# A change to a kernel

A Trainium2 kernel in Tile for eight cores. Each change is traced through the code before it is run; then its result is given, and at the end why.

## The inputs

From the reference program:

~~~python
kernel_name = 'mk_seq_preln_d1_jaxref_r4_3eaa76'
~~~

The reference program's inputs, by name, type and shape, before any split over the cores:

~~~text
L0_attn_x: bfloat16 [8, 1024, 256]
L0_attn_Win0: bfloat16 [768, 256]
L0_attn_bin0: bfloat16 [768]
L0_attn_Wout0: bfloat16 [256, 256]
L0_attn_bout0: bfloat16 [256]
L0_attn_Win1: bfloat16 [768, 256]
L0_attn_bin1: bfloat16 [768]
L0_attn_Wout1: bfloat16 [256, 256]
L0_attn_bout1: bfloat16 [256]
L0_attn_Win2: bfloat16 [768, 256]
L0_attn_bin2: bfloat16 [768]
L0_attn_Wout2: bfloat16 [256, 256]
L0_attn_bout2: bfloat16 [256]
L0_ffn_routing_W: bfloat16 [8, 256]
L0_ffn_expert_bias: bfloat16 [8]
L0_ffn_sW1: bfloat16 [256, 128]
L0_ffn_sb1: bfloat16 [128]
L0_ffn_sW2: bfloat16 [128, 256]
L0_ffn_sb2: bfloat16 [256]
L0_ffn_rW1: bfloat16 [8, 256, 128]
L0_ffn_rb1: bfloat16 [8, 128]
L0_ffn_rW2: bfloat16 [8, 128, 256]
L0_ffn_rb2: bfloat16 [8, 256]
~~~

## The kernel

This version passes the check below. Parts that the changes do not touch are left out, as marked.

~~~python
# ... lines 1 to 3 stand in the diff
from concourse.masks import make_identity
DT = mybir.dt
BF, F16, F32, FR = DT.bfloat16, DT.float16, DT.float32, DT.float32r
A = mybir.AluOpType
AF = mybir.ActivationFunctionType
AX = mybir.AxisListType
SCALE = 1.0 / (32.0 ** 0.5)
EPS = 1e-5
NMM, NS = 4, 2
# ... lines 13 to 94 stand in the diff
    out = outs[0]
    every = nc.dram_tensor("every_rows", [8, 8, 128, 256], BF)
    from contextlib import ExitStack
    es = ExitStack()
    with es:
        cst = es.enter_context(tc.tile_pool(name="cst", bufs=1))
        wrk = es.enter_context(tc.tile_pool(name="wrk", bufs=2))
        ldes = ExitStack()
        pmm = es.enter_context(tc.tile_pool(name="pmm", bufs=NMM, space=bass.MemoryType.PSUM))
        pS = es.enter_context(tc.tile_pool(name="pS", bufs=NS, space=bass.MemoryType.PSUM))
        ld = ldes.enter_context(tc.tile_pool(name="ld", bufs=1))
        def mmt(shape, dt=F32):
            return pmm.tile(shape, dt, tag="mm", name="mm")
        nc.scalar.preload_act_table_set("natural_log_exp_and_others")
        xt = cst.tile([128, 8, 256], BF, name="xt")
        xr = x[0].rearrange("(t p) d -> p t d", p=128)
        nc.sync.dma_start(out=xt[:, 0:4], in_=xr[:, 0:4])
        wn = []
        for l in range(3):
            w = ld.tile([128, 6, 256], BF, name=f"wn{l}")
            (nc.scalar if l == 0 else nc.sync).dma_start(
                out=w[:], in_=ins[f"L0_attn_Win{l}"][:, :].rearrange("(n p) m -> p n m", p=128))
            wo = ld.tile([128, 2, 256], BF, name=f"won{l}")
            nc.sync.dma_start(
                out=wo[:], in_=ins[f"L0_attn_Wout{l}"][:, :].rearrange("(n p) m -> p n m", p=128))
            wn.append((w, wo))
        brow = ld.tile([33, 128], BF, name="brow")
        for l in range(3):
            nc.sync.dma_start(out=brow[6 * l:6 * l + 6], in_=ins[f"L0_attn_bin{l}"][:].rearrange("(r c) -> r c", c=128))
            nc.sync.dma_start(out=brow[18 + 2 * l:20 + 2 * l], in_=ins[f"L0_attn_bout{l}"][:].rearrange("(r c) -> r c", c=128))
        nc.sync.dma_start(out=brow[24:25], in_=ins["L0_ffn_sb1"][:].rearrange("(r c) -> r c", c=128))
        nc.sync.dma_start(out=brow[25:33], in_=ins["L0_ffn_rb1"][:, :])
        bo2row = cst.tile([1, 256], BF, name="bo2row")
        nc.sync.dma_start(out=bo2row[:], in_=ins["L0_attn_bout2"][:].rearrange("(r c) -> r c", r=1))
        nc.sync.dma_start(out=xt[:, 4:8], in_=xr[:, 4:8])
        rwn = ld.tile([8, 256], BF, name="rwn")
        nc.sync.dma_start(out=rwn[:], in_=ins["L0_ffn_routing_W"][:, :])
        ebb = cst.tile([128, 8], BF, name="ebb")
        nc.sync.dma_start(out=ebb[:], in_=ins["L0_ffn_expert_bias"][:].rearrange("(r c) -> r c", r=1).broadcast_to([128, 8]))
        idf = cst.tile([128, 128], F32, name="idf")
        make_identity(nc, idf[:])
        idb = cst.tile([128, 128], BF, name="idb")
        nc.vector.tensor_copy(idb[:], idf[:])
        ones_b = cst.tile([128, 128], BF, name="ones_b")
        nc.vector.memset(ones_b[:], 1.0)
        ones_f = cst.tile([128, 32], F32, name="ones_f")
        nc.vector.memset(ones_f[:], 1.0)
        ones_h = cst.tile([128, 32], F16, name="ones_h")
        nc.vector.memset(ones_h[:], 1.0)
        epst = cst.tile([128, 1], F32, name="epst")
        nc.vector.memset(epst[:], EPS)
        tiny = cst.tile([128, 1], F32, name="tiny")
        nc.vector.memset(tiny[:], 1e-35)
        sel = cst.tile([8, 8, 128], BF, name="sel")
        nc.vector.tensor_copy(sel[:], idb[0:8, 0:8].unsqueeze(2).broadcast_to([8, 8, 128]))
        shp = []
        for g in range(2):
            s = cst.tile([128, 4, 4, 32], BF, name=f"shp{g}")
            nc.vector.memset(s[:], 0.0)
            shp.append(s)
        xTh = cst.tile([128, 2, 512], FR, tag="curh1", name="xTh")
        xTl = cst.tile([128, 2, 512], FR, tag="curl1", name="xTl")
        mv = cst.tile([128, 4, 2], F32, name="mv")
        for t in range(4):
            st = wrk.tile([128, 6], F32, name="st")
            nc.vector.bn_stats(st[:], xt[:, t])
            nc.vector.bn_aggr(mv[:, t], st[:])
        rstd = cst.tile([128, 4], F32, name="rstd")
        mh = cst.tile([128, 4], F32, name="mh")
        nc.vector.memset(mh[:], -0.5)
# ... lines 165 to 173 stand in the diff
                nc.tensor.transpose(ps[:, 128 * t:128 * t + 128], xn[:, t, 128 * m:128 * m + 128], idf[:])
            nc.scalar.copy(xTh[:, m], ps[:])
            nc.vector.tensor_tensor(xTl[:, m], ps[:], xTh[:, m].bitcast(F32), A.subtract)
        bT = cst.tile([128, 33], F32, name="bT")
        wT, woT, bo = [None] * 3, [None] * 3, [None] * 2
        psb = mmt([128, 64], BF)
        nc.tensor.transpose(psb[:, 0:33], brow[:], idb[0:33, 0:33])
        nc.vector.tensor_copy(bT[:], psb[:, 0:33])
        def prep_win(l):
            w, _ = wn[l]
            t_ = (ld if l == 0 else cst).tile([128, 2, 768], FR, name=f"wT{l}")
            wT[l] = t_
            def half(m):
                ps = mmt([128, 1024], BF)
                for n in range(6):
                    nc.tensor.transpose(ps[:, 128 * n:128 * n + 128], w[:, n, 128 * m:128 * m + 128], idb[:])
                (nc.vector.tensor_copy if m else nc.scalar.copy)(t_[:, m], ps[:, 0:768])
            return [lambda m=m: half(m) for m in range(2)]
        def prep_wout(l):
            _, wo = wn[l]
            to = cst.tile([128, 2, 256], FR, name=f"woT{l}")
            woT[l] = to
            def go():
                ps = mmt([128, 1024], BF)
                for m in range(2):
                    for n in range(2):
                        nc.tensor.transpose(ps[:, 256 * m + 128 * n:256 * m + 128 * n + 128],
                                            wo[:, n, 128 * m:128 * m + 128], idb[:])
                nc.vector.tensor_copy(to[:], ps[:, 0:512])
            def bias():
                bv = cst.tile([128, 2, 2], FR, name=f"bv{l}")
                nc.vector.tensor_copy(bv[:], bT[:, 6 * l + 4:6 * l + 6].unsqueeze(2).broadcast_to([128, 2, 2]))
                b_ = cst.tile([128, 2], F32, name=f"boe{l}")
                ps = mmt([128, 2, 2])
                for n in range(2):
                    for m in range(2):
                        nc.tensor.matmul(ps[:, n], lhsT=to[:, m, 128 * n:128 * n + 128], rhs=bv[:, m], start=m == 0, stop=m == 1)
                nc.vector.tensor_tensor(b_[:], ps[:, :, 0], bT[:, 18 + 2 * l:20 + 2 * l], A.add)
                bo[l] = b_
            def bias2():
                bv2 = ld.tile([128, 2, 128], FR, name="bv2")
                nc.vector.tensor_copy(bv2[:], bT[:, 16:18].unsqueeze(2).broadcast_to([128, 2, 128]))
                ps = mmt([128, 256])
                for m in range(2):
                    nc.tensor.matmul(ps[:], lhsT=bv2[:, m], rhs=to[:, m], start=m == 0, stop=False)
                nc.tensor.matmul(ps[:], lhsT=ones_b[0:1, :], rhs=bo2row[:], start=False, stop=True)
                nc.vector.tensor_copy(bo2[:], ps[:])
                psr = mmt([128, 64], BF)
# ... lines 222 to 224 left out
            return [go, bias if l < 2 else bias2]
        bo2 = cst.tile([128, 256], F32, name="bo2")
        rwT = cst.tile([128, 2, 8], BF, name="rwT")
        def split(hi, lo, ps, bias=None):
            if bias is None:
                nc.scalar.copy(hi, ps)
                nc.vector.tensor_tensor(lo, ps, hi.bitcast(F32), A.subtract)
            else:
                nc.scalar.activation(hi, ps, AF.Identity, bias=bias)
                nc.vector.scalar_tensor_tensor(lo, ps, bias, hi.bitcast(F32), A.add, A.subtract)
        geo = [
            dict(C=128, S=64, rows=512, blocks=[(0, 512)], vbase=[64 * c for c in range(7)], sb=[(0, 4), (4, 7)]),
            dict(C=256, S=192, rows=832, blocks=[(0, 512), (512, 320)],
                 vbase=[192 * c + 128 * t for c in range(4) for t in range(2)], sb=[(0, 2), (2, 4)]),
            dict(C=512, S=448, rows=960, blocks=[(0, 512), (512, 448)],
                 vbase=[448 * c + 128 * t for c in range(2) for t in range(4)], sb=[(0, 1), (1, 2)]),
        ]
        L = []
        for l in range(3):
            R = geo[l]["rows"]
            QK = F32 if l == 0 else FR
            nv = len(geo[l]["vbase"])
            d = dict(geo[l])
            d["qh"] = cst.tile([128, 2, R], QK, tag=f"qh{l % 2}", name="qh")
            d["kh"] = cst.tile([128, 2, R], QK, tag=f"kh{l % 2}", name="kh")
            if l:
                d["ql"] = cst.tile([128, 2, R], FR, tag=f"ql{l % 2}", name="ql")
                d["kl"] = cst.tile([128, 2, R], FR, tag=f"kl{l % 2}", name="kl")
            d["V"] = cst.tile([128, nv, 256], F32 if l == 0 else BF, tag=f"V{l % 2}", name="V")
            if l == 1:
                d["Vl"] = cst.tile([128, nv, 256], BF, tag="Vl", name="Vl")
            d["cur"] = (xTh, xTl) if l == 0 else tuple(
                cst.tile([128, 2, 1024], FR, tag=f"cur{x_}{l - 1}", name="cur") for x_ in "hl")
            L.append(d)
        def qkv_items(l, bi):
            d = L[l]
            b0, bn = d["blocks"][bi]
            curs = d["cur"]
            def qk(n):
                ps = mmt([128, 512])
                i = 0
                for cur in curs:
                    for m in range(2):
                        nc.tensor.matmul(ps[:, 0:bn], lhsT=wT[l][:, m, 128 * n:128 * n + 128],
                                         rhs=cur[:, m, b0:b0 + bn], start=i == 0, stop=i == 3)
                        i += 1
                g = n % 2
                bias = bT[:, 6 * l + n:6 * l + n + 1] if n < 2 else None
                nm = "q" if n < 2 else "k"
                hi = d[nm + "h"][:, g, b0:b0 + bn]
                if l == 0:
                    if bias is not None:
                        nc.vector.tensor_scalar(hi, ps[:, 0:bn], bias, None, A.add)
# ... lines 278 to 284 stand in the diff
                    vb = d["vbase"][vi]
                    i = 0
                    for cur in curs:
                        for m in range(2):
                            nc.tensor.matmul(ps[:, x_], lhsT=cur[:, m, vb:vb + 128], rhs=wT[l][:, m, 512:768],
                                             start=i == 0, stop=i == 3)
                            i += 1
                nn = len(vis)
                vs = d["V"][:, vis[0]:vis[0] + nn]
                nc.scalar.copy(vs, ps[:, 0:nn])
                if l == 1:
                    nc.vector.tensor_tensor(d["Vl"][:, vis[0]:vis[0] + nn], ps[:, 0:nn], vs, A.subtract)
            vl = [vi for vi, vb in enumerate(d["vbase"]) if (vb + 128 <= b0 + bn) and (bi == 0 or vb + 128 > b0)]
            its = [lambda n=n: qk(n) for n in (0, 2, 1, 3)]
            for i in range(0, len(vl), 2):
                its.append(lambda v=vl[i:i + 2]: vv(v))
            return its
        units = [(l, s, g) for l in range(3) for s in range(2) for g in range(2)]
        US = {}
        def ugeo(u):
            l, s, g = u
            d = L[l]
            c0, c1 = d["sb"][s]
            chs = list(range(c0, c1))
            return l, s, g, d, chs, d["C"], d["S"], len(chs) * d["C"], d["C"] // 128
        def p1_items(u):
            l, s, g, d, chs, C, S, W, nkt = ugeo(u)
            st = US[u] = {}
            qh, kh = d["qh"], d["kh"]
            c0 = chs[0]
            if l == 0:
                us = [[(c - c0, 128 * (c - c0), S * c, S * c) for c in chs]]
            elif l == 1:
                us = [[(2 * (c - c0) + t, 256 * t, S * c + 128 * t, S * c) for t in range(2)] for c in chs]
            else:
                us = [[(t, 0, S * c0 + 128 * t, S * c0)] for t in range(4)]
            def go(un, p):
                if "mx" not in st:
                    st["mx"] = wrk.tile([128, 4, 4], F32, name="mx")
                tiles = [mmt([128, 512]) for _ in range(2)]
                for ui, (qt, col, q0, k0) in enumerate(un):
                    for hh in range(2):
                        r = slice(64 * p + 32 * hh, 64 * p + 32 * hh + 32)
                        nc.tensor.matmul(tiles[hh][:, col:col + C], lhsT=qh[r, g, q0:q0 + 128],
                                         rhs=kh[r, g, k0:k0 + C], start=ui == 0, stop=ui == len(un) - 1)
                q0 = un[0][0]
                for hh in range(2):
                    nc.vector.tensor_reduce(
                        st["mx"][:, q0:q0 + len(un), 2 * p + hh],
                        tiles[hh][:, 0:len(un) * C].rearrange("q (t k) -> q t k", k=C),
                        axis=AX.X, op=A.max, negate=True)
            return [lambda un=un, p=p: go(un, p) for un in us for p in range(2)]
        def shiftA(u):
            l, s, g, d, chs, C, S, W, nkt = ugeo(u)
            st = US[u]
            nqt = W // 128
            sh, mx = shp[g], st["mx"]
            nc.vector.tensor_copy(sh[:, 0:nqt, :, 0], mx[:, 0:nqt])
            nc.vector.tensor_tensor(sh[:, 0:nqt, :, 1], mx[:, 0:nqt], sh[:, 0:nqt, :, 0], A.subtract)
        def shiftB(u):
            l, s, g, d, chs, C, S, W, nkt = ugeo(u)
            st = US[u]
            nqt = W // 128
            sh = shp[g]
            pt = mmt([128, 512], BF)
            for t in range(nqt):
                nc.tensor.transpose(pt[:, 128 * t:128 * t + 128], sh[:, t].rearrange("p h r -> p (h r)"), idb[:])
            shT = st["shT"] = wrk.tile([128, 512], BF, name="shT")
            nc.vector.tensor_copy(shT[:, 0:W], pt[:, 0:W])
        def p2(u, kt):
            l, s, g, d, chs, C, S, W, nkt = ugeo(u)
            st = US[u]
            P = st["P", kt] = (ld.tile([128, 4, 512], F32, tag="P0", name="P", bufs=2) if l == 0
                               else wrk.tile([128, 4, 512], [F32, F16, BF][l], tag="P", name="P", bufs=5))
            ps = [pS.tile([128, 2, 512], F32, tag="S", name="S2") for _ in range(2)]
            terms = [(d["kh"], d["qh"])] if l == 0 else [(d["kh"], d["qh"]), (d["kh"], d["ql"]), (d["kl"], d["qh"])]
            for ti, (ka, qa) in enumerate(terms):
                for ci, c in enumerate(chs):
                    for j in range(4):
                        r = slice(32 * j, 32 * j + 32)
                        nc.tensor.matmul(ps[j // 2][:, j % 2, C * ci:C * ci + C],
                                         lhsT=ka[r, g, S * c + 128 * kt:S * c + 128 * kt + 128],
                                         rhs=qa[r, g, S * c:S * c + C],
                                         start=ti == 0 and ci == 0, stop=False)
            for j in range(4):
                r = slice(32 * j, 32 * j + 32)
                nc.tensor.matmul(ps[j // 2][:, j % 2, 0:W], lhsT=ones_b[r, :], rhs=st["shT"][r, 0:W], start=False, stop=True)
            for p in range(2):
                nc.scalar.activation(P[:, 2 * p:2 * p + 2, 0:W], ps[p][:, :, 0:W], AF.Exp, scale=SCALE)
        def pv(u, hf):
            l, s, g, d, chs, C, S, W, nkt = ugeo(u)
            st = US[u]
            if hf == 0:
                st["oh"] = wrk.tile([128, 512], FR, tag=f"oh{g}", name="oh", bufs=1)
                st["O"] = (st["oh"],)
                if l < 2:
                    st["ol"] = wrk.tile([128, 512], FR, tag=f"ol{g}", name="ol", bufs=1)
                    st["O"] = (st["oh"], st["ol"])
            q0, q1 = 256 * hf, min(256 * hf + 256, W)
            w = q1 - q0
            cs = [(max(q0, C * ci), min(q1, C * ci + C), c) for ci, c in enumerate(chs) if C * ci < q1 and C * ci + C > q0]
            acc = mmt([128, 512])
            ones = [ones_f, ones_h, ones_b][l]
            vs = [d["V"], d["Vl"]] if l == 1 else [d["V"]]
            for kt in range(nkt):
                P = st["P", kt]
                for j in range(4):
                    nc.tensor.matmul(acc[32 * j:32 * j + 32, 256:256 + w], lhsT=ones[:, 0:32], rhs=P[:, j, q0:q1],
                                     start=kt == 0, stop=False, tile_position=(0, 32 * j))
                for vi_, Vx in enumerate(vs):
                    for ci, (x0, x1_, c) in enumerate(cs):
                        for j in range(4):
                            nc.tensor.matmul(acc[32 * j:32 * j + 32, x0 - q0:x1_ - q0],
                                             lhsT=Vx[:, (c * nkt + kt), 128 * g + 32 * j:128 * g + 32 * j + 32],
                                             rhs=P[:, j, x0:x1_], start=False,
                                             stop=kt == nkt - 1 and vi_ == len(vs) - 1 and ci == len(cs) - 1,
                                             tile_position=(0, 32 * j))
            rinv = wrk.tile([128, 256], F32, name="rinv")
            nc.scalar.activation(rinv[:, 0:w], acc[:, 256:256 + w], AF.Ln)
            nc.scalar.activation(rinv[:, 0:w], rinv[:, 0:w], AF.Exp, scale=-1.0)
            oh = st["oh"][:, q0:q1]
            if l < 2:
                of = wrk.tile([128, 256], F32, name="of")
                nc.vector.tensor_tensor(of[:, 0:w], acc[:, 0:w], rinv[:, 0:w], A.mult)
                nc.gpsimd.tensor_copy(oh, of[:, 0:w])
                nc.gpsimd.tensor_tensor(st["ol"][:, q0:q1], of[:, 0:w], oh.bitcast(F32), A.subtract)
            else:
                nc.vector.tensor_tensor(oh, acc[:, 0:w], rinv[:, 0:w], A.mult)
        def outproj_items(l, s):
            W = ugeo((l, s, 0))[7]
            nh, nl = L[l + 1]["cur"]
            def go(n):
                On = [US[l, s, g]["O"] for g in range(2)]
                ps = mmt([128, 512])
                i = 0
                for ti in range(2):
                    for m in range(2):
                        nc.tensor.matmul(ps[:, 0:W], lhsT=woT[l][:, m, 128 * n:128 * n + 128],
                                         rhs=On[m][ti][:, 0:W], start=i == 0, stop=i == 3)
                        i += 1
# ... lines 425 to 435 stand in the diff
            ps = mmt([128, 256])
            for m in range(2):
                nc.tensor.matmul(ps[:], lhsT=On[m][0][:, 128 * t:128 * t + 128], rhs=woT[2][:, m],
                                 start=m == 0, stop=m == 1)
            xb = ffn.tile([128, 256], F32, name="xb")
            nc.gpsimd.tensor_tensor(xb[:], xt[:, 4 * si + t], bo2[:], A.add)
            nc.vector.tensor_tensor(x1[:, t], ps[:], xb[:], A.add)
            st = ffn.tile([128, 6], F32, name="st2")
            m2 = ffn.tile([128, 2], F32, name="m2")
            nc.vector.bn_stats(st[:], x1[:, t])
            nc.vector.bn_aggr(m2[:], st[:])
            r2 = ffn.tile([128, 1], F32, name="r2")
            nc.scalar.activation(r2[:], m2[:, 1:2], AF.Ln, bias=epst[:])
            nc.scalar.activation(r2[:], r2[:], AF.Exp, scale=-0.5)
            hb = ffn.tile([128, 256], BF, name="hb")
# ... lines 451 to 462 stand in the diff
                for m in range(2):
                    nc.tensor.matmul(lg[:, t], lhsT=hT[:, m, 128 * t:128 * t + 128], rhs=rwT[:, m], start=m == 0, stop=m == 1)
            lo_ = ffn.tile([128, 4, 8], F32, name="lo_")
            nc.vector.tensor_tensor(lo_[:], lg[:], ebb[:].unsqueeze(1).broadcast_to([128, 4, 8]), A.add)
            top = ffn.tile([128, 4, 8], F32, name="top")
            for t in range(4):
                nc.vector.max(top[:, t], lo_[:, t])
            ab = ffn.tile([128, 4, 8], F32, name="ab")
            nc.scalar.activation(ab[:], lo_[:], AF.Abs)
            nc.scalar.activation(ab[:], ab[:], AF.Exp, scale=-1.0)
            nc.scalar.activation(ab[:], ab[:], AF.Ln, bias=1.0)
            sp = ffn.tile([128, 4, 8], F32, name="sp")
            nc.vector.scalar_tensor_tensor(sp[:], lo_[:], 0.0, ab[:], A.max, A.add)
            nc.scalar.activation(sp[:], sp[:], AF.Ln, bias=tiny[:])
            nc.scalar.activation(sp[:], sp[:], AF.Exp, scale=0.5)
            mk = ffn.tile([128, 4, 8], F32, name="mk")
            nc.vector.tensor_tensor(mk[:], lo_[:], top[:, :, 1:2].broadcast_to([128, 4, 8]), A.is_ge)
            cc = FS["cc"] = ffn.tile([128, 4, 16], BF, name="cc")
# ... lines 481 to 491 stand in the diff
            H = FS["H"]
            ps = mmt([128, 512])
# ... lines 494 to 507 stand in the diff
            nc.tensor.matmul(ps[:], lhsT=FS["cT"][:, ts_], rhs=b2[:], start=True, stop=False)
            for e in range(9):
                nc.tensor.matmul(ps[:], lhsT=H[:, e, ts_], rhs=w2[:, e], start=False, stop=e == 8)
            nc.vector.tensor_tensor(yo[:, t], ps[:], x1[:, t], A.add)
            pc_ = 4 * si + t
            inc = cc_.remote_dma_broadcast_einops(every[pc_], yo[:, t], remote_sem=cc_.sems[pc_], repeat="R p f -> S R p f")
            cc_.wait_inc(cc_.sems[pc_], inc, acquire=[every[pc_]])
            nc.sync.dma_start(out=out[:, 128 * pc_:128 * pc_ + 128, :], in_=every[pc_])
        cc_ = es.enter_context(tc.collective(replica_groups=[list(range(8))], shared_outs=[every[i] for i in range(8)], sems=8))
        ENG = mybir.EngineType
        with tc.manual_schedule(engines={ENG.PE, ENG.Activation}):
            G = Sched()
            def closeld():
                nonlocal ffn, w1, w2, b2
                ldes.close()
                ffn = es.enter_context(tc.tile_pool(name="ffn", bufs=2, reuse_waits="tile"))
                w1 = ffn.tile([128, 9, 2, 128], BF, name="w1", bufs=1)
                nc.sync.dma_start(out=w1[:, 0], in_=ins["L0_ffn_sW1"][:, :].rearrange("(m p) h -> p m h", p=128))
                nc.sync.dma_start(out=w1[:, 1:9], in_=ins["L0_ffn_rW1"][:, :, :].rearrange("e (m p) h -> p e m h", p=128))
                w2 = ffn.tile([128, 9, 256], BF, name="w2", bufs=1)
                nc.sync.dma_start(out=w2[:, 0], in_=ins["L0_ffn_sW2"][:, :])
                nc.sync.dma_start(out=w2[:, 1:9], in_=ins["L0_ffn_rW2"][:, :, :].rearrange("e h d -> h e d"))
                b2 = ffn.tile([9, 256], BF, name="b2", bufs=1)
# ... lines 531 to 543 stand in the diff
                    if l:
                        base += [("op", l - 1, bi, n) for n in range(2)]
# ... lines 546 to 554 stand in the diff
                nkt = geo[l]["C"] // 128
                blks = range(min(s_ + 1, len(geo[l]["blocks"])))
                qk = [("qkv", l, b_, 2 * g + i) for b_ in blks for i in range(2)]
                vv = [("qkv", l, b_, i) for b_ in blks for i in range(4, 8) if ("qkv", l, b_, i) in G.items]
# ... lines 559 to 609 stand in the diff
~~~

## The check

Each version is built for the chip and then run in the instruction-level simulator with its race detector on. The run must end, and the outputs must be finite and agree with the reference within bounds. A version can fail by a data race, a semaphore race, a deadlock, NaN or inf, wrong values, a read of memory that it has not written, or a refusal by the build. The simulator fills memory that was never written with NaN and refuses most reads of bytes that still belong to an earlier tile. Tile gives a tile its slot at its first write; tiles of one tag take their slots in the order in which the code first writes them, while other ready work may be reordered; a deadlock over slots is found when the kernel is built.

## Change 1, to the kernel above

~~~diff
--- before.py
+++ after.py
@@ -1,3 +1,4 @@
+import random
 import concourse.bass as bass
 import concourse.tile as tile
 from concourse import mybir
@@ -13,82 +14,131 @@
 def input_shard_spec():
     return {"L0_attn_x": (("core_a", "core_b", "hbm"), None, None)}
 class Sched:
+    TICK, ENTRY = 3.413, 3060.0
     def __init__(self):
         self.items = {}
-    def add(self, name, fn, deps, ph, mm=(), S=(), take=(), free=(), free_at=None):
-        self.items[name] = dict(name=name, fn=fn, deps=list(deps), ph=ph, mm=list(mm), S=list(S), take=list(take),
-                                free=list(free), free_at=free_at, idx=len(self.items))
+    def add(self, name, fn, deps, ph, mm=(), S=(), take=(), free=(), free_at=None, w=1.0, tbl=None, unlock=False):
+        self.items[name] = dict(name=name, fn=fn, deps=list(deps), ph=ph, take=list(take), need=[("mm", p) for p in mm] + [("S", p) for p in S]
+                                + [(r, tok) for r, tok in take], free=list(free), free_at=free_at, idx=len(self.items),
+                                w=w, tbl=tbl, unlock=unlock)
     def rings(self, **kw):
-        self.R = {k: [0.0] * n for k, n in kw.items()}
-        self.ptr = {k: 0 for k in kw}
-    def run(self):
+        self.size = kw
+    def levels(self):
         its = self.items
         succ = {k: [] for k in its}
         for k, it in its.items():
             for d in it["deps"]:
                 succ[d].append(k)
+        self.succ = succ
         lvl = {}
         def level(k):
             if k not in lvl:
-                lvl[k] = sum(p[1] + 0.1 for p in its[k]["ph"]) + max([level(x) for x in succ[k]], default=0.0)
+                lvl[k] = sum(p[1] * (1.3 if p[0] == "PE" else 1.0) + 0.15 for p in its[k]["ph"]) + max([level(x) for x in succ[k]], default=0.0)
             return lvl[k]
         for k in its:
             level(k)
+        return lvl
+    def plan(self, lvl, tol, bucket):
+        its, succ = self.items, self.succ
+        R = {k: [0.0] * n for k, n in self.size.items()}
+        ptr = {k: 0 for k in R}
         free = dict(PE=0.0, ACT=0.0, DVE=0.0, POOL=0.0, SP=0.0)
-        done, owner, left = {}, {}, dict(its)
-        def slots(it):
-            need = [("mm", ph) for ph in it["mm"]] + [("S", ph) for ph in it["S"]] + [(r, tok) for r, tok in it["take"]]
-            used, t, out = {}, 0.0, []
-            for r, what in need:
-                o = used.get(r, 0)
-                used[r] = o + 1
-                if o >= len(self.R[r]):
+        cols = {}
+        done, owner, order, when = {}, {}, [], {}
+        lock = None
+        nd = {k: len(it["deps"]) for k, it in its.items()}
+        rdy_t = {k: 0.0 for k in its}
+        avail = {k for k, n in nd.items() if n == 0}
+        def pe(t, dur, w):
+            while dur > 1e-9:
+                i = int(t / self.TICK)
+                sp = 1.0 if cols.get(i - 1, 0.0) >= self.ENTRY else 0.5
+                step = min(dur / sp, (i + 1) * self.TICK - t + 1e-6)
+                cols[i] = cols.get(i, 0.0) + step * sp * 2400 * w
+                dur -= step * sp
+                t += step
+            return t
+        while avail:
+            best = None
+            for k in avail:
+                it = its[k]
+                if lock is not None and it["tbl"] is not None and it["tbl"] != lock:
                     continue
-                i = (self.ptr[r] + o) % len(self.R[r])
-                if self.R[r][i] is None:
-                    return None, None
-                t = max(t, self.R[r][i])
-                out.append((r, i, what))
-            return t, out
-        order = []
-        while left:
-            best = None
-            for k, it in left.items():
-                if any(d not in done for d in it["deps"]):
-                    continue
-                t, sl = slots(it)
-                if t is None:
-                    continue
-                rdy = max([t] + [done[d] + 0.1 for d in it["deps"]])
-                stall = max(0.0, rdy - free["PE"])
-                key = (round(stall / 0.15) if stall > 0.1 else 0, -lvl[k], it["idx"])
-                if best is None or key < best[0]:
-                    best = (key, k, rdy, sl)
-            assert best, list(left)[:10]
-            _, k, rdy, sl = best
-            it = left.pop(k)
-            t, ends = rdy, []
+                t, used, sl = rdy_t[k], {}, []
+                for r, what in it["need"]:
+                    o = used.get(r, 0)
+                    used[r] = o + 1
+                    n = self.size[r]
+                    if o >= n:
+                        continue
+                    i = (ptr[r] + o) % n
+                    v = R[r][i]
+                    if v is None:
+                        break
+                    t = max(t, v)
+                    sl.append((r, i, what))
+                else:
+                    stall = max(0.0, t - free["PE"])
+                    key = (int((stall - tol) / bucket) + 1 if stall > tol else 0, -lvl[k], it["idx"])
+                    if best is None or key < best[0]:
+                        best = (key, k, t, sl, used)
+            if best is None:
+                return None
+            _, k, t, sl, used = best
+            it = its[k]
+            avail.discard(k)
+            ends, pv = [], None
             for e, dur in it["ph"]:
-                t = max(t, free[e]) + dur
+                if pv is not None:
+                    t += 0.3 if e == "PE" else 0.2 if pv == "PE" else 0.12
+                t = max(t, free[e])
+                if e == "PE":
+                    when.setdefault(k, t)
+                    t = pe(t, dur, it["w"])
+                else:
+                    t += dur
                 free[e] = t
                 ends.append(t)
-                t += 0.08
-            done[k] = ends[-1]
+                pv = e
+            done[k] = t
+            if it["tbl"] not in (None, "exp"):
+                lock = it["tbl"]
+            if it["unlock"]:
+                lock = None
             for r, i, what in sl:
                 if r in ("mm", "S"):
-                    self.R[r][i] = ends[what] + 0.08
+                    R[r][i] = ends[what] + 0.3
                 else:
-                    self.R[r][i] = None
+                    R[r][i] = None
                     owner[what] = (r, i)
-            for r, n in (("mm", len(it["mm"])), ("S", len(it["S"]))) + tuple((r, 1) for r, _ in it["take"]):
-                self.ptr[r] = (self.ptr[r] + n) % len(self.R[r])
+            for r, n in used.items():
+                ptr[r] = (ptr[r] + n) % self.size[r]
             for tok in it["free"]:
                 if tok in owner:
                     r, i = owner[tok]
-                    self.R[r][i] = ends[it["free_at"] if it["free_at"] is not None else -1]
+                    R[r][i] = ends[it["free_at"] if it["free_at"] is not None else -1] + 0.1
             order.append(k)
-            it["fn"]()
-        self.order, self.end = order, max(free.values())
+            for x in succ[k]:
+                nd[x] -= 1
+                rdy_t[x] = max(rdy_t[x], t + 0.3)
+                if nd[x] == 0:
+                    avail.add(x)
+        if len(order) < len(its):
+            return None
+        return max(free.values()), order, when
+    def run(self, tries=120):
+        rng = random.Random(7)
+        lvl = self.levels()
+        best = None
+        for i in range(tries):
+            amp = 0.0 if i < 6 else rng.choice([2.0, 5.0, 10.0])
+            lv = {k: v + amp * rng.random() for k, v in lvl.items()}
+            p = self.plan(lv, rng.choice([0.05, 0.15, 0.3]) if i else 0.1, rng.choice([0.15, 0.4, 1.0]) if i else 0.15)
+            if p and (best is None or p[0] < best[0]):
+                best = p
+        self.best = best
+        for k in best[1]:
+            self.items[k]["fn"]()
 def kernel(tc, ins, outs):
     nc = tc.nc
     x = ins["L0_attn_x"]
@@ -165,9 +215,9 @@
         ve = cst.tile([128, 4], F32, name="ve")
         nc.vector.tensor_scalar(ve[:], mv[:, :, 1], EPS, None, A.add)
         nc.gpsimd.tensor_tensor(rstd[:], ve[:], mh[:], A.pow)
-        xn = ld.tile([128, 4, 256], F32, name="xn")
+        xn = ld.tile([128, 4, 512], F32, tag="P0", name="xn", bufs=2)
         for t in range(4):
-            nc.vector.tensor_scalar(xn[:, t], xt[:, t], mv[:, t, 0:1], rstd[:, t:t + 1], A.subtract, A.mult)
+            nc.vector.tensor_scalar(xn[:, t, 0:256], xt[:, t], mv[:, t, 0:1], rstd[:, t:t + 1], A.subtract, A.mult)
         for m in range(2):
             ps = mmt([128, 512])
             for t in range(4):
@@ -278,7 +328,13 @@
                     else:
                         nc.scalar.copy(hi, ps[:, 0:bn])
                 else:
-                    split(hi, d[nm + "l"][:, g, b0:b0 + bn], ps[:, 0:bn], bias)
+                    full = wrk.tile([128, 512], F32, name="full")
+                    if bias is not None:
+                        nc.scalar.activation(full[:, 0:bn], ps[:, 0:bn], AF.Identity, bias=bias)
+                    else:
+                        nc.scalar.copy(full[:, 0:bn], ps[:, 0:bn])
+                    nc.gpsimd.tensor_copy(hi, full[:, 0:bn])
+                    nc.gpsimd.tensor_tensor(d[nm + "l"][:, g, b0:b0 + bn], full[:, 0:bn], hi.bitcast(F32), A.subtract)
             def vv(vis):
                 ps = mmt([128, 2, 256])
                 for x_, vi in enumerate(vis):
@@ -425,11 +481,12 @@
                 o0 = 512 * s
                 split(nh[:, n, o0:o0 + W], nl[:, n, o0:o0 + W], ps[:, 0:W], bo[l][:, n:n + 1])
             return [lambda n=n: go(n) for n in range(2)]
-        FS = {}
+        FSS = [{}, {}]
         def ffn1(si, t):
+            FS = FSS[si]
             if t == 0:
-                FS["x1"] = ffn.tile([128, 4, 256], F32, name="x1", bufs=1)
-                FS["hT"] = ffn.tile([128, 2, 512], BF, name="hT")
+                FS["x1"] = ffn.tile([128, 4, 256], F32, name="x1")
+                FS["hT"] = ffn.tile([128, 2, 512], BF, name="hT", bufs=1)
                 FS["cT"] = ffn.tile([9, 512], BF, name="cT")
             x1 = FS["x1"]
             On = [US[2, si, g]["O"] for g in range(2)]
@@ -451,12 +508,14 @@
             nc.vector.tensor_scalar(hb[:], x1[:, t], m2[:, 0:1], r2[:], A.subtract, A.mult)
             FS["hb", t] = hb
         def ffn2(si, t):
+            FS = FSS[si]
             hT, hb = FS["hT"], FS["hb", t]
             pt = mmt([128, 512], BF)
             for m in range(2):
                 nc.tensor.transpose(pt[:, 128 * m:128 * m + 128], hb[:, 128 * m:128 * m + 128], idb[:])
             nc.vector.tensor_copy(hT[:, :, 128 * t:128 * t + 128], pt[:, 0:256].rearrange("p (m c) -> p m c", m=2))
         def router(si):
+            FS = FSS[si]
             hT = FS["hT"]
             lg = mmt([128, 4, 8])
             for t in range(4):
@@ -481,11 +540,13 @@
             nc.vector.memset(cc[:, :, 8:16], 1.0)
             nc.vector.tensor_tensor(cc[:, :, 0:8], mk[:], sp[:], A.mult)
         def ffn3(si):
+            FS = FSS[si]
             pc = mmt([128, 512], BF)
             for t in range(4):
                 nc.tensor.transpose(pc[0:9, 128 * t:128 * t + 128], FS["cc"][:, t, 0:9], idb[:])
             nc.vector.tensor_copy(FS["cT"][:], pc[0:9, :])
-        def ffnH(e):
+        def ffnH(si, e):
+            FS = FSS[si]
             hT, cT = FS["hT"], FS["cT"]
             if e == 0:
                 FS["H"] = ffn.tile([128, 9, 512], BF, name="H", bufs=1)
@@ -494,14 +555,16 @@
             for m in range(2):
                 nc.tensor.matmul(ps[:], lhsT=w1[:, e, m], rhs=hT[:, m], start=m == 0, stop=m == 1)
             nc.scalar.activation(H[:, e], ps[:], AF.Silu, bias=bT[:, 24 + e:25 + e])
-        def ffnC(e):
+        def ffnC(si, e):
+            FS = FSS[si]
             H, cT = FS["H"], FS["cT"]
             pb = mmt([128, 512])
             nc.tensor.matmul(pb[:], lhsT=sel[:, e - 1], rhs=cT[0:8, :], start=True, stop=True)
             nc.vector.tensor_tensor(H[:, e], pb[:], H[:, e], A.mult)
         def ffny(si, t):
+            FS = FSS[si]
             if t == 0:
-                FS["yo"] = ffn.tile([128, 4, 256], BF, name="yo")
+                FS["yo"] = ffn.tile([128, 4, 256], BF, name="yo", bufs=1)
             yo, H, x1 = FS["yo"], FS["H"], FS["x1"]
             ps = mmt([128, 256])
             ts_ = slice(128 * t, 128 * t + 128)
@@ -531,13 +594,13 @@
                 nc.sync.dma_start(out=b2[0:8], in_=ins["L0_ffn_rb2"][:, :])
                 nc.sync.dma_start(out=b2[8:9], in_=ins["L0_ffn_sb2"][:].rearrange("(r c) -> r c", r=1))
             ffn = w1 = w2 = b2 = None
-            EV = 0.68
+            AC, DV, MMT = 0.48, 0.6, 0.85
             for l in range(3):
                 for m, f in enumerate(prep_win(l)):
-                    G.add(("win", l, m), f, [], [("PE", 0.5), ("DVE" if m else "ACT", 0.95)], mm=[1])
+                    G.add(("win", l, m), f, [], [("PE", 0.35), ("DVE", 0.45) if m else ("ACT", 0.7)], mm=[1])
                 f, fb = prep_wout(l)
-                G.add(("wo", l), f, [], [("PE", 0.4), ("DVE", 0.5)], mm=[1])
-                G.add(("wob", l), fb, [("wo", l)], [("DVE", 0.1), ("PE", 0.5), ("DVE", 0.3)], mm=[2])
+                G.add(("wo", l), f, [], [("PE", 0.25), ("DVE", 0.33)], mm=[1])
+                G.add(("wob", l), fb, [("wo", l)], [("DVE", 0.1), ("PE", 0.4), ("DVE", 0.2)], mm=[2] if l < 2 else [2, 2])
             for l in range(3):
                 for bi in range(len(geo[l]["blocks"])):
                     base = [("win", l, 0), ("win", l, 1)]
@@ -546,9 +609,13 @@
                     if l == 2:
                         base += [("pv", u, h) for u in units if u[0] == 0 for h in range(2)]
                     for i, f in enumerate(qkv_items(l, bi)):
-                        two = l and i < 4 or l == 1
-                        ev = [("ACT", EV), ("DVE", EV)] if two else [("DVE" if i in (0, 2) else "ACT", EV)]
-                        G.add(("qkv", l, bi, i), f, base, [("PE", 1.06)] + ev, mm=[len(ev)])
+                        if i < 4:
+                            ev = [("ACT", AC), ("POOL", 0.6), ("POOL", 1.3)] if l else [("DVE", DV) if i in (0, 2) else ("ACT", AC)]
+                            rel = 1
+                        else:
+                            ev = [("ACT", AC)] + ([("DVE", DV)] if l == 1 else [])
+                            rel = len(ev)
+                        G.add(("qkv", l, bi, i), f, base, [("PE", MMT)] + ev, mm=[rel])
             prev = None
             for u in units:
                 l, s_, g = u
@@ -559,51 +626,53 @@
                 p1 = p1_items(u)
                 for i, f in enumerate(p1):
                     G.add(("p1", u, i), f, qk + ([("p1", u, i - 1)] if i else []),
-                          [("PE", 1.1 if l == 0 else 0.3), ("DVE", 0.63), ("DVE", 0.63)], mm=[1, 2],
+                          [("PE", 0.85 if l == 0 else 0.22), ("DVE", DV), ("DVE", DV)], mm=[1, 2], w=0.5,
                           take=[("mx", ("mx", u))] if i == 0 else [])
-                G.add(("shA", u), lambda u=u: shiftA(u), [("p1", u, len(p1) - 1)], [("DVE", 0.15), ("DVE", 0.15)], free=[("mx", u)])
-                G.add(("shB", u), lambda u=u: shiftB(u), [("shA", u)], [("PE", 0.3), ("DVE", 0.35)], mm=[1], take=[("shT", ("shT", u))])
+                G.add(("shA", u), lambda u=u: shiftA(u), [("p1", u, len(p1) - 1)], [("DVE", 0.08), ("DVE", 0.08)], free=[("mx", u)])
+                G.add(("shB", u), lambda u=u: shiftB(u), [("shA", u)], [("PE", 0.22), ("DVE", 0.33)], mm=[1], take=[("shT", ("shT", u))])
                 for kt in range(nkt):
                     G.add(("p2", u, kt), lambda u=u, kt=kt: p2(u, kt), [("shB", u)] + ([prev] if prev else []),
-                          [("PE", 1.4 if l == 0 else 1.1), ("ACT", 1.05), ("ACT", 1.05)], S=[1, 2],
-                          take=[("P0" if l == 0 else "P", ("P", u, kt))],
+                          [("PE", 1.07 if l == 0 else 0.85), ("ACT", 0.91), ("ACT", 0.91)], S=[1, 2],
+                          take=[("P0" if l == 0 else "P", ("P", u, kt))], tbl="exp",
                           free=[("shT", u)] if kt == nkt - 1 else [])
                     prev = ("p2", u, kt)
                 for h in range(2):
-                    ph = [("PE", [1.05, 0.8, 1.05][l]), ("ACT", 0.42), ("ACT", 0.42), ("DVE", 0.42)]
+                    ph = [("PE", [0.85, 0.64, 0.85][l]), ("ACT", 0.27), ("ACT", 0.31), ("DVE", 0.34)]
                     if l < 2:
-                        ph += [("POOL", 0.6), ("POOL", 0.65)]
+                        ph += [("POOL", 0.34), ("POOL", 0.68)]
                     G.add(("pv", u, h), lambda u=u, h=h: pv(u, h), vv + [prev] + ([("pv", u, 0)] if h else []), ph, mm=[3],
-                          take=[(f"O{g}", ("O", u))] if h == 0 else [],
+                          take=[(f"O{g}", ("O", u))] if h == 0 else [], tbl="exp",
                           free=[("P", u, kt) for kt in range(nkt)] if h else [], free_at=0)
                 if g == 1 and l < 2:
                     for n, f in enumerate(outproj_items(l, s_)):
                         G.add(("op", l, s_, n), f, [("pv", (l, s_, x_), h) for x_ in range(2) for h in range(2)] + [("wob", l)] + ([("op", l, s_, 0)] if n else []),
-                              [("PE", 1.06), ("ACT", EV), ("DVE", EV)], mm=[2],
+                              [("PE", MMT), ("ACT", AC), ("DVE", DV)], mm=[2],
                               free=[("O", (l, s_, x_)) for x_ in range(2)] if n else [], free_at=0)
             G.add("closeld", closeld, [("wob", l) for l in range(3)] + [("win", l, m) for l in range(3) for m in range(2)]
                   + [("pv", u, h) for u in units if u[0] == 0 for h in range(2)] + [("qkv", 0, 0, i) for i in range(8) if ("qkv", 0, 0, i) in G.items], [("SP", 0.5)])
-            def hall():
-                for e in range(9):
-                    ffnH(e)
+            def hlast(si):
+                ffnH(si, 8)
                 nc.scalar.preload_act_table_set("natural_log_exp_and_others")
             for si in range(2):
                 for t in range(4):
                     G.add(("f1", si, t), lambda si=si, t=t: ffn1(si, t),
-                          ["closeld", ("wob", 2)] + [("pv", (2, si, g), t // 2) for g in range(2)] + ([("f1", si, t - 1)] if t else [])
-                          + ([("fy", 0, i) for i in range(4)] if si else []),
-                          [("PE", 0.28), ("DVE", 0.4), ("DVE", 0.35), ("DVE", 0.1), ("ACT", 0.25), ("ACT", 0.25), ("DVE", 0.25)],
-                          mm=[1], free=[("O", (2, si, x_)) for x_ in range(2)] if t == 3 else [], free_at=0)
-                    G.add(("f2", si, t), lambda si=si, t=t: ffn2(si, t), [("f1", si, t)], [("PE", 0.15), ("DVE", 0.25)], mm=[1])
+                          ["closeld", ("wob", 2)] + [("pv", (2, si, g), t // 2) for g in range(2)] + ([("f1", si, t - 1)] if t else []),
+                          [("PE", 0.22), ("DVE", 0.34), ("DVE", 0.34), ("DVE", 0.08), ("ACT", 0.2), ("ACT", 0.1), ("DVE", 0.33)],
+                          mm=[1], free=[("O", (2, si, x_)) for x_ in range(2)] if t == 3 else [], free_at=0, tbl="exp")
+                    G.add(("f2", si, t), lambda si=si, t=t: ffn2(si, t), [("f1", si, t)] + ([("H", 0, e) for e in range(9)] if si else []), [("PE", 0.1), ("DVE", 0.2)], mm=[1])
                 f2 = [("f2", si, t) for t in range(4)]
                 G.add(("rt", si), lambda si=si: router(si), f2,
-                      [("PE", 0.3), ("DVE", 0.15)] + [("DVE", 0.1)] * 4 + [("ACT", 0.25)] * 3 + [("DVE", 0.1)] + [("ACT", 0.25)] * 2 + [("DVE", 0.1)] * 2, mm=[1])
-                G.add(("H", si), hall, f2, [("ACT", 1.3)] + [("PE", 0.53), ("ACT", 0.62)] * 9 + [("ACT", 1.3)], mm=[18])
-                G.add(("f3", si), lambda si=si: ffn3(si), [("rt", si)], [("PE", 0.3), ("DVE", 0.35)], mm=[1])
-                for e in range(1, 9):
-                    G.add(("C", si, e), lambda e=e: ffnC(e), [("f3", si), ("H", si)] + ([("C", si, e - 1)] if e > 1 else []), [("PE", 0.27), ("DVE", 0.68)], mm=[1])
+                      [("PE", 0.25), ("DVE", 0.1)] + [("DVE", 0.08)] * 4 + [("ACT", 0.13)] * 3 + [("DVE", 0.1)] + [("ACT", 0.15)] * 2 + [("DVE", 0.1)] * 2,
+                      mm=[1], tbl="exp")
+                G.add(("f3", si), lambda si=si: ffn3(si), [("rt", si)], [("PE", 0.22), ("DVE", 0.33)], mm=[1])
+                for e in range(9):
+                    G.add(("H", si, e), (lambda e=e, si=si: ffnH(si, e)) if e < 8 else (lambda si=si: hlast(si)), [("rt", si)] + ([("H", si, e - 1)] if e else []),
+                          ([("ACT", 1.3)] if e == 0 else []) + [("PE", 0.43), ("ACT", 0.57)] + ([("ACT", 1.3)] if e == 8 else []),
+                          mm=[2 if e == 0 else 1], tbl=f"silu{si}", unlock=e == 8)
+                    if e:
+                        G.add(("C", si, e), lambda e=e, si=si: ffnC(si, e), [("f3", si), ("H", si, e)], [("PE", 0.22), ("DVE", DV)], mm=[1])
                 for t in range(4):
-                    G.add(("fy", si, t), lambda si=si, t=t: ffny(si, t), [("C", si, 8)] + ([("fy", si, t - 1)] if t else []),
-                          [("PE", 1.35), ("DVE", 0.4), ("POOL", 1.0)], mm=[1])
+                    G.add(("fy", si, t), lambda si=si, t=t: ffny(si, t), [("C", si, e) for e in range(1, 9)] + [("H", si, 0)] + ([("fy", si, t - 1)] if t else []),
+                          [("PE", 1.07), ("DVE", 0.34), ("POOL", 1.0), ("SP", 2.0)], mm=[1])
             G.rings(mm=NMM, S=NS, mx=2, shT=2, P0=2, P=5, O0=1, O1=1)
             G.run()
~~~

### Trace

1. Hunks in order:
   - `import random`; `Sched` becomes a cost model with up to 120 random trials, and the best plan is emitted.
   - `xn` moves to ld tag `P0`, shape [128,4,512], bufs=2.
   - The l>0 q/k evacuation goes through a new wrk tile `full`: ACT writes it, POOL makes hi and lo.
   - `FS` becomes `FSS[si]`; `x1` gets bufs 2, `hT` and `yo` get bufs=1, `H` stays at bufs=1.
   - `ffnH` and `ffnC` take `si`.
   - Costs and `mm` releases change.
   - `("f1",1,t)` loses its deps on `("fy",0,i)`. `("f2",1,t)` gains deps on `("H",0,e)`. H is split into nine items with a table lock. `fy` deps are rewritten.

2. `xn`: `xn[:, t, 0:256]` is written, and the transposes read `128 * m:128 * m + 128` with m=0,1, so columns 0 to 255. All reads are bytes just written. The `P0` tiles follow: the first P takes the second slot, the next waits for the transposes, which are emitted earlier. Closed.

3. `full`: ACT writes `full[:, 0:bn]`, POOL copies it to `hi` (FR), and POOL subtracts `hi.bitcast(F32)`. Everything POOL touches is in SBUF; PSUM is read by ACT only. `pv` already makes `oh` and `ol` in this form. The two POOL instructions meet on the same partitions, and Tile adds the semaphore for the read of `hi`. Values: hi+lo equals `full`, the same split as before. Does l=2's `qh`, which shares tag `qh0` with l=0, wait on later work? `base` for l=2 holds every l=0 `pv`, so its readers precede. Closed.

4. Space is near the limit, so in bytes per partition.
   - cst: xt 4096, small constants, sel and shp 5920, cur tags 32768, mv/rstd/mh/ve 128, bT 160, wT1 and wT2 12288, woT 6144, bv/boe 128, bo2 and rwT 1056, q/k 57344, V tags 15360. Sum 135392.
   - wrk: st 64, mx 128, shT 2048, P 20480, O tags 8192, rinv and of 4096, full 4096. Sum 39104.
   - Left of 212992: 38496.
   - ld: 9216+3072+256+512+16384+6144+1024 = 36608.
   - ffn: w1, w2, b2 9728; xb 2048; x1 8192; hT 2048; cT 2048; st2/m2/r2 192; hb 1024; router tiles 1280; cc 256; H 9216; yo 2048. Sum 38080.
   - 416 bytes remain. Three lines of `bias2` are left out, but they were there before. It fits on the printed lines.

5. `x1` has two slots for si=0,1. `cT` has two. `hT` has one: its second tile is first written by `f2(1,*)`, which depends on all `("H",0,e)`, and `("H",0,0)` depends on `rt(0)`. Every reader of the first `hT` is therefore emitted before. Closed.

6. `hb` has two slots, and `f1(1,2)` may be emitted before `f2(1,0)`. Does it block? The `hb` write is on DVE, which is outside `manual_schedule(engines={ENG.PE, ENG.Activation})`, so it can be delayed while other DVE work passes. `m2` and `r2` for t=2,3 use their two slots. PE and ACT continue through H(0) to `f2(1,0)`. No cycle.

7. `H` has one slot: `FS["H"] = ffn.tile([128, 9, 512], BF, name="H", bufs=1)`. The second tile is first written by the ACT Silu of `("H",1,0)`. The first is read by `C(0,e)` on DVE and by the PE matmuls of `fy(0,t)`. What puts `fy(0,3)` before `H(1,0)`? The chain is H(1,0) ← rt(1) ← f2(1,t) ← f1(1,t) and H(0,e). The removed line `([("fy", 0, i) for i in range(4)] if si else [])` was the only link. No ring models it: `G.rings(mm=NMM, S=NS, mx=2, shT=2, P0=2, P=5, O0=1, O1=1)`.

8. Consequence if `fy(0,3)` is emitted late. PE and ACT keep emission order. ACT stops at Silu H(1,0) until H(0) is released, so until PE has run `fy(0,3)`. PE can run ahead only while `mm` tiles remain, four in all. H(1,0), H(1,1), C(1,1), H(1,2) would each hold one, because ACT or the DVE multiply behind it cannot read and finish. With four such tiles ahead of `fy(0,3)`, PE waits for a slot and ACT waits for PE: a cycle. With fewer it drains.

9. Where does the planner put `fy(0,3)`? `fy(0,t)` depends on `fy(0,t-1)`, whose modelled end includes PE 1.07, DVE 0.34, POOL 1.0, SP 2.0 and gaps, about 5.1. Call T0 the end of H(0,8). fy(0,0) starts near T0+1, and fy(0,3) near T0+16.

10. H(1,0) starts after the remaining `f1(1,t)` (about 3 each), `f2`, and `rt(1)` (about 3 to 4). The lock bars `f1` while H(0) runs. The stall bucket comes first in the key, so H(0,0) is taken once rt(0) is finished and PE would idle. rt(0) ends after four chained `f1(0,t)`, f2 and the router, about 16 to 21 behind pv(2,0,1). The eight remaining l=2 `p2` items take about 15 of ACT. So H(0) begins near the end of attention, with two to four `f1(1,t)` left. H(1,0) then lands about T0+10 to T0+16, or near T0+4 if all `f1(1,t)` came first.

11. H(1,e) items are chained and take about 1.5 each, the first about 3 with its table load. A lead of 5 or 6 over fy(0,3) places H(1,0), H(1,1), C(1,1), H(1,2) in front of it. Could the search avoid this? It minimises `max(free.values())`, and a late fy(0,3) costs nothing in that model, so nothing steers away. If H(0) began several `p2` earlier, fy(0,3) would come first and the kernel would be sound. The order cannot be fixed exactly by hand.

12. `yo` bufs=1: fy(1,0) needs C(1,8) and so comes about 14 or more after H(1,0), while fy(0,*) has the lower index at equal level. It is unlikely to be overtaken. The table lock frees at H(si,8), where `preload_act_table_set` is issued, so no exp or ln lands inside the Silu run.

13. Weighing: space fits by 416 bytes, and values and operands are sound. The open fault is the single `H` slot with no edge or ring from `fy(0,*)` to `H(1,0)`. Under the planner's own costs the overlap looks somewhat more likely than not, and it would be met as a slot deadlock at build. The forecast is a deadlock, with real doubt over the emitted order.

Verdict before the run: it deadlocks (chance of passing: 43 in 100).

### Result

The version passed the check.

## Why change 1 passed

A near version was refused by the build:

~~~text
ValueError: Not enough space for pool "ld" with 39.75 kb per partition, max_allocated=0 in MemoryType.SB. There was 37.4375 kb per partition left
Pool allocated at kernel.py:174
~~~

From that version to this one:

~~~diff
--- before.py
+++ after.py
@@ -216,7 +216,7 @@
         nc.vector.tensor_scalar(ve[:], mv[:, :, 1], EPS, None, A.add)
         nc.gpsimd.tensor_tensor(rstd[:], ve[:], mh[:], A.pow)
-        xn = ld.tile([128, 4, 256], F32, name="xn")
+        xn = ld.tile([128, 4, 512], F32, tag="P0", name="xn", bufs=2)
         for t in range(4):
-            nc.vector.tensor_scalar(xn[:, t], xt[:, t], mv[:, t, 0:1], rstd[:, t:t + 1], A.subtract, A.mult)
+            nc.vector.tensor_scalar(xn[:, t, 0:256], xt[:, t], mv[:, t, 0:1], rstd[:, t:t + 1], A.subtract, A.mult)
         for m in range(2):
             ps = mmt([128, 512])
@@ -487,5 +487,5 @@
             if t == 0:
                 FS["x1"] = ffn.tile([128, 4, 256], F32, name="x1")
-                FS["hT"] = ffn.tile([128, 2, 512], BF, name="hT")
+                FS["hT"] = ffn.tile([128, 2, 512], BF, name="hT", bufs=1)
                 FS["cT"] = ffn.tile([9, 512], BF, name="cT")
             x1 = FS["x1"]
@@ -565,5 +565,5 @@
             FS = FSS[si]
             if t == 0:
-                FS["yo"] = ffn.tile([128, 4, 256], BF, name="yo")
+                FS["yo"] = ffn.tile([128, 4, 256], BF, name="yo", bufs=1)
             yo, H, x1 = FS["yo"], FS["H"], FS["x1"]
             ps = mmt([128, 256])
@@ -660,5 +660,5 @@
                           [("PE", 0.22), ("DVE", 0.34), ("DVE", 0.34), ("DVE", 0.08), ("ACT", 0.2), ("ACT", 0.1), ("DVE", 0.33)],
                           mm=[1], free=[("O", (2, si, x_)) for x_ in range(2)] if t == 3 else [], free_at=0, tbl="exp")
-                    G.add(("f2", si, t), lambda si=si, t=t: ffn2(si, t), [("f1", si, t)], [("PE", 0.1), ("DVE", 0.2)], mm=[1])
+                    G.add(("f2", si, t), lambda si=si, t=t: ffn2(si, t), [("f1", si, t)] + ([("H", 0, e) for e in range(9)] if si else []), [("PE", 0.1), ("DVE", 0.2)], mm=[1])
                 f2 = [("f2", si, t) for t in range(4)]
                 G.add(("rt", si), lambda si=si: router(si), f2,
~~~

The tightest place is SBUF space. The new `full` tile takes 2 x 2048 = 4096 bytes in `wrk`, and the near version's message leaves 37.4375 KiB, or 38336 bytes, for `ld`.

With `xn` in a tag of its own, `ld` is 9216+3072+256+512+4096+16384+6144+1024 = 40704 bytes. That is exactly the message's 39.75 KiB.

The line `xn = ld.tile([128, 4, 512], F32, tag="P0", name="xn", bufs=2)` puts `xn` in slots that `P` already needs, so `ld` falls to 36608. The transposes read only columns 0 to 255, which `xn[:, t, 0:256]` writes.

`ffn` opens after `ldes.close()` and takes 38080 bytes, which leaves 256. With `hT` and `yo` double it would need 42176 and exceed the space too (not run).

The single `hT` slot is kept safe by `[("H", 0, e) for e in range(9)] if si else []`. It places every reader of the first `hT` before `f2(1,t)` in PE order.

The rule that a pool must fit in what is left comes from the message, the sharing of slots by tag from the code.

The single `H` slot has no edge from `fy(0,t)` to `H(1,0)`. The build found no cycle, so the chosen order likely kept `fy(0,3)` close enough. That order is not printed.

On a chip. No chip run of this version is shown, and a pass in the simulator leaves that open.

The trace in hindsight. Step 13's forecast went wrong, and it rested on the estimates of steps 10 and 11. Step 9's interval of about 5.1 between `fy` items follows from the printed costs. Step 8 rightly made the deadlock depend on about four `mm` tiles ahead of `fy(0,3)`. Steps 10 and 11 estimated starts by hand ("T0+10 to T0+16") for a search with random levels and stall tolerances, and step 13 turned a possible order into "somewhat more likely than not". The printed `plan` picks by stall bucket before level, and `run` keeps one fixed-seed winner. Only running that search could settle the order, as step 11 half admits; the hand estimate tested no such plan. The missing edge itself is real, and the passing version still has it, protected only by the emitted order.

Step 4's sum for `ld` is exact. Its 38496 bytes left are 160 more than the message's 38336, from something not identified in the printed lines, so the "416 bytes" of steps 4 and 13 should be 256.

To carry over. When a tile is added beside pools that nearly fill SBUF, sum each later pool in bytes by tag and `bufs`, both before and after `ldes.close()`. When `bufs` drops to 1 under a manual PE order, look for the dependency that puts all old readers before the next first write, and treat a missing one as a risk that depends on the emitted order.
